# A change to a kernel

A Trainium2 kernel in Tile for eight cores. Each change is traced through the code before it is run; then its result is given, and at the end why.

## The inputs

From the reference program:

~~~python
kernel_name = 'mk_perceiver_d1_seqx_r2_d00bf1'
~~~

The reference program's inputs, by name, type and shape, before any split over the cores:

~~~text
x: bfloat16 [1, 512, 512]
ctx_1024: bfloat16 [1, 8192, 512]
L0_xattn_Wq: bfloat16 [512, 512]
L0_xattn_bq: bfloat16 [512]
L0_xattn_Wk: bfloat16 [512, 512]
L0_xattn_bk: bfloat16 [512]
L0_xattn_Wv: bfloat16 [512, 512]
L0_xattn_bv: bfloat16 [512]
L0_xattn_Wo: bfloat16 [512, 512]
L0_xattn_bo: bfloat16 [512]
L0_attn_W_Q: bfloat16 [512, 512]
L0_attn_W_K: bfloat16 [512, 512]
L0_attn_W_V: bfloat16 [512, 512]
L0_attn_W_O: bfloat16 [512, 512]
L0_attn_q_ln_w: bfloat16 [32]
L0_attn_q_ln_b: bfloat16 [32]
L0_attn_k_ln_w: bfloat16 [32]
L0_attn_k_ln_b: bfloat16 [32]
L0_attn_sparse_W_V: bfloat16 [16, 32, 128]
L0_attn_sparse_W_O: bfloat16 [16, 128, 32]
L0_ffn_Wg: bfloat16 [512, 8]
L0_ffn_W1: bfloat16 [8, 512, 1024]
L0_ffn_b1: bfloat16 [8, 1024]
L0_ffn_W2: bfloat16 [8, 1024, 512]
L0_ffn_b2: bfloat16 [8, 512]
~~~

## The kernel

This version passes the check below. Parts that the changes do not touch are left out, as marked.

~~~python
import concourse.bass as bass
import concourse.tile as tile
from concourse import mybir
from concourse.masks import make_identity
from concourse.kernels.custom_comms.mesh import tile_mesh_allgather_device, tile_mesh_alltoall_device
BF = mybir.dt.bfloat16
F32 = mybir.dt.float32
I32 = mybir.dt.int32
ACT = mybir.ActivationFunctionType
OP = mybir.AluOpType
AX = mybir.AxisListType
PSUM = bass.MemoryType.PSUM
GROUPS = [list(range(8))]
ALL = ("core_a", "core_b", "hbm")
def input_shard_spec():
    return {
        "L0_ffn_W1": (ALL, None, None),
        "L0_ffn_b1": (ALL, None),
        "L0_ffn_W2": (ALL, None, None),
    }
def kernel(tc, ins, outs):
    nc = tc.nc
# ... lines 23 to 26 left out
    V, S, T, G, SY = nc.vector, nc.scalar, nc.tensor, nc.gpsimd, nc.sync
    from contextlib import ExitStack
    with ExitStack() as st:
        cst = st.enter_context(tc.tile_pool(name="cst", bufs=1))
        wk = st.enter_context(tc.tile_pool(name="wk", bufs=2))
        w1p = st.enter_context(tc.tile_pool(name="w1p", bufs=1))
        pp = st.enter_context(tc.tile_pool(name="pp", bufs=4))
        ps_s = st.enter_context(tc.tile_pool(name="ps_s", bufs=3, space=PSUM))
        ps_o = st.enter_context(tc.tile_pool(name="ps_o", bufs=1, space=PSUM))
        ps_m = st.enter_context(tc.tile_pool(name="ps_m", bufs=1, space=PSUM))
        S.preload_act_table_set("natural_log_exp_and_others")
        def mm(o, l, r, start=True, stop=True, tp=None):
            T.matmul(o, lhsT=l, rhs=r, start=start, stop=stop, tile_position=tp)
        xs = cst.tile([128, 4, 512], BF, name="xs", tag="E")
        WkT = cst.tile([128, 4, 512], BF, name="WkT")
        WqT = cst.tile([128, 4, 512], BF, name="WqT")
        WvT = cst.tile([128, 4, 512], BF, name="WvT")
        WoT = cst.tile([128, 4, 512], BF, name="WoT")
        WOT = cst.tile([128, 4, 512], BF, name="WOT")
        ctxT = cst.tile([128, 4, 1024], BF, name="ctxT", tag="A")
        def wload(t, n, lo, hi):
            SY.dma_start_transpose(out=t[:, :, lo * 128:hi * 128], in_=ins[n][lo * 128:hi * 128, :])
        def cload(k):
            SY.dma_start_transpose(out=ctxT[:, :, k * 256:(k + 1) * 256],
                                   in_=ctx[0, bass.ds(pid * 1024 + k * 256, 256), :])
# ... lines 52 to 63 left out
        wT = cst.tile([128, 2, 4, 512], BF, name="wT")
        for i, n in enumerate(("L0_attn_W_Q", "L0_attn_W_K")):
            SY.dma_start_transpose(out=wT[:, i], in_=ins[n][:, :])
        idw = cst.tile([128, 512], BF, name="idw")
        V.memset(idw[:], 0.0)
        idb = cst.tile([128, 128], BF, name="idb")
        make_identity(nc, idb[:])
        eps = cst.tile([128, 1], F32, name="eps")
        G.memset(eps[:], 1e-5)
        tiny = cst.tile([64, 1], F32, name="tiny")
        G.memset(tiny[:], 1e-18)
        rowok = cst.tile([64, 1], BF, name="rowok")
# ... lines 76 to 78 left out
        def col4(name, dram, eng):
            t = cst.tile([128, 4], BF, name=name)
            eng.dma_start(out=t[:], in_=dram.rearrange("(c p) -> p c", p=128))
            f = cst.tile([128, 4], F32, name=name + "f")
            G.tensor_copy(f[:], t[:])
            return f
        bq = col4("bq", ins["L0_xattn_bq"], S)
        ones = cst.tile([128, 128], BF, name="ones")
        G.memset(ones[:], 1.0)
        bvf = col4("bv", ins["L0_xattn_bv"], G)
        blk = cst.tile([128, 128], BF, name="blk")
# ... lines 90 to 92 left out
        zero = cst.tile([128, 32], BF, name="zero")
        G.memset(zero[:], 0.0)
        def ln_stats(xin, n, name):
            st6 = wk.tile([n, 6], F32, name=name + "6")
            V.bn_stats(st6[:], xin)
            mv = wk.tile([n, 2], F32, name=name + "mv")
            V.bn_aggr(mv[:], st6[:])
            rs = wk.tile([n, 1], F32, name=name + "rs")
            S.activation(rs[:], mv[:, 1:2], ACT.Ln, bias=eps[:n])
            S.activation(rs[:], rs[:], ACT.Exp, scale=-0.5)
            return mv, rs
        xnT = cst.tile([128, 4, 512], BF, name="xnT", tag="F")
        qT = cst.tile([128, 4, 512], BF, name="qT", tag="C")
        kT = cst.tile([128, 4, 1024], BF, name="kT", tag="D")
        vN = cst.tile([128, 4, 8, 128], BF, name="vN", tag="B")
        snd = cst.tile([128, 4, 8, 128], BF, name="snd")
        rcv = cst.tile([128, 4, 8, 128], BF, name="rcv")
        rdall = cst.tile([128, 4, 64], F32, name="rdall")
        aT = cst.tile([128, 4, 64], BF, name="aT")
        SC = 32 ** -0.5
        def warm(n, rhs=None):
            p = ps_m.tile([128, 512], F32, name="pm")
            for _ in range(n):
                mm(p[:], idw[:, 0:128], idw[:] if rhs is None else rhs)
        def x_tiles():
            xn = [wk.tile([128, 512], BF, name=f"xn{i % 2}") for i in range(4)]
            warm(7)
            sts = {}
            def apply(i):
                mv, rs = sts[i]
                V.tensor_scalar(xn[i][:], xs[:, i, :], mv[:, 0:1], rs[:], OP.subtract, OP.mult)
                pt = ps_s.tile([128, 4, 128], BF, name="sp")
                for c in range(4):
                    T.transpose(pt[:, c, :], xn[i][:, c * 128:(c + 1) * 128], idb[:])
                if i < 2:
                    warm(1)
                return pt
            pts = {}
            sts[0] = ln_stats(xs[:, 0, :], 128, "lx0")
            sts[1] = ln_stats(xs[:, 1, :], 128, "lx1")
            pts[0] = apply(0)
            sts[2] = ln_stats(xs[:, 2, :], 128, "lx2")
            pts[1] = apply(1)
            S.copy(xnT[:, :, 0:128], pts[0][:])
            sts[3] = ln_stats(xs[:, 3, :], 128, "lx3")
            pts[2] = apply(2)
            S.copy(xnT[:, :, 128:256], pts[1][:])
            pts[3] = apply(3)
            V.tensor_copy(xnT[:, :, 256:384], pts[2][:])
            S.copy(xnT[:, :, 384:512], pts[3][:])
        def q_unit(g, pool=ps_m, nm="pm"):
            p = pool.tile([128, 512], F32, name=nm)
            for c in range(4):
                mm(p[:], WqT[:, c, g * 128:(g + 1) * 128], xnT[:, c, :], c == 0, c == 3)
            if g == 0:
                S.activation(qT[:, g, 0:256], p[:, 0:256], ACT.Identity, bias=bq[:, g:g + 1])
                V.tensor_scalar(qT[:, g, 256:512], p[:, 256:512], bq[:, g:g + 1], 0.0, OP.add, OP.bypass)
            else:
                V.tensor_scalar(qT[:, g, :], p[:], bq[:, g:g + 1], 0.0, OP.add, OP.bypass)
        def k_unit(g, hf, lo=0, hi=512, eng="V"):
            ks = slice(hf * 512 + lo, hf * 512 + hi)
            p = ps_m.tile([128, hi - lo], F32, name="pm")
            for c in range(4):
                mm(p[:], WkT[:, c, g * 128:(g + 1) * 128], ctxT[:, c, ks], c == 0, c == 3)
            if eng == "S":
                S.copy(kT[:, g, ks], p[:])
            else:
                V.tensor_copy(kT[:, g, ks], p[:])
        def v_unit(g, lo, hi):
            p = ps_m.tile([128, hi - lo, 128], F32, name="pm")
            for kt in range(lo, hi):
                for c in range(4):
                    mm(p[:, kt - lo, :], ctxT[:, c, kt * 128:(kt + 1) * 128], WvT[:, c, g * 128:(g + 1) * 128], c == 0, c == 3)
            V.tensor_copy(vN[:, g, lo:hi, :], p[:])
        def combine(g):
            p = ps_m.tile([128, 128], F32, name="pm")
            for r in range(8):
                mm(p[:], idb[:], rcv[:, g, r, :], r == 0, r == 7)
            V.reciprocal(rdall[:, g, :], p[:, 64:128])
            V.tensor_tensor(aT[:, g, :], p[:, 0:64], rdall[:, g, :], OP.mult)
        xo = cst.tile([64, 512], BF, name="xo")
        SY.dma_start(out=xo[:], in_=x[0, bass.ds(pid * 64, 64), :])
        bor = cst.tile([1, 512], BF, name="bor")
        SY.dma_start(out=bor[0:1, :], in_=ins["L0_xattn_bo"][:].rearrange("(o d) -> o d", o=1))
        wv = cst.tile([128, 4, 512], BF, name="wv")
        SY.dma_start(out=wv[:], in_=ins["L0_attn_W_V"].rearrange("(g p) d -> p g d", p=128))
        aff = cst.tile([128, 4], BF, name="aff")
# ... lines 180 to 182 left out
        afff = cst.tile([128, 4], F32, name="afff")
        G.tensor_scalar(afff[:, 0:2], aff[:, 0:2], SC, 0.0, OP.mult, OP.bypass)
        G.tensor_copy(afff[:, 2:4], aff[:, 2:4])
        swv = cst.tile([128, 16, 128], BF, name="swv")
        for h in range(4):
            SY.dma_start(out=swv[32 * h:32 * h + 32], in_=ins["L0_attn_sparse_W_V"].rearrange("h j k -> j h k"))
        swo = cst.tile([128, 16, 32], BF, name="swo")
        SY.dma_start(out=swo[:], in_=ins["L0_attn_sparse_W_O"].rearrange("h k d -> k h d"))
        wg = cst.tile([128, 4, 8], BF, name="wg")
        SY.dma_start(out=wg[:], in_=ins["L0_ffn_Wg"].rearrange("(c p) e -> p c e", p=128))
        w1 = cst.tile([128, 4, 1024], BF, name="w1")
        SY.dma_start(out=w1[:], in_=ins["L0_ffn_W1"][0].rearrange("(c p) h -> p c h", p=128))
        w2 = cst.tile([128, 8, 512], BF, name="w2")
        SY.dma_start(out=w2[:], in_=ins["L0_ffn_W2"][0].rearrange("(c p) h -> p c h", p=128))
        b1 = cst.tile([128, 8], BF, name="b1")
        SY.dma_start(out=b1[:], in_=ins["L0_ffn_b1"][0].rearrange("(c p) -> p c", p=128))
        b1f = cst.tile([128, 8], F32, name="b1f")
        G.tensor_copy(b1f[:], b1[:])
        b2 = cst.tile([8, 512], BF, name="b2")
        SY.dma_start(out=b2[:], in_=ins["L0_ffn_b2"][:, :])
        bvr = cst.tile([128, 4, 64], BF, name="bvr")
        for c in range(4):
            G.tensor_scalar(bvr[:, c, :], ones[:, 0:64], bvf[:, c:c + 1], 0.0, OP.mult, OP.bypass)
        U = cst.tile([128, 4, 256], BF, name="U")
        vwb = cst.tile([128, 4, 16], BF, name="vwb")
        owT = cst.tile([128, 32], BF, name="owT")
        Mt = cst.tile([64, 8, 512], BF, name="Mt", tag="B")
        G.memset(vwb[:], 0.0)
        G.memset(owT[:], 0.0)
        pool_work = []
        def halve(src, dst, w):
            pool_work.append(lambda w=w: G.tensor_tensor(dst[:, :, 0:w], src[:, :, 0:w], src[:, :, w:2 * w], OP.add))
            while w > 1:
                w //= 2
                pool_work.append(lambda w=w: G.tensor_tensor(dst[:, :, 0:w], dst[:, :, 0:w], dst[:, :, w:2 * w], OP.add))
        vh = w1p.tile([128, 16, 64], F32, name="below")
        halve(swv[:], vh, 64)
        def fold_v():
            for h in range(4):
                hs = slice(32 * h, 32 * h + 32)
                G.tensor_scalar(vwb[hs, h, :], vh[hs, :, 0], 1.0 / 128, 0.0, OP.mult, OP.bypass)
        pool_work.append(fold_v)
        for i in range(2):
            wh = wT[:, i].rearrange("p c (h d) -> p (c h) d", d=32)
            wm = w1p.tile([128, 64, 16], F32, name=f"wm{i}", tag=("z", "junk")[i])
# ... lines 228 to 233 left out
        def u_unit(c0):
            p = ps_m.tile([128, 2, 4, 64], F32, name="pm")
            for c in range(2):
                for g in range(4):
                    mm(p[:, c, g, :], wv[:, g, (c0 + c) * 128:(c0 + c + 1) * 128], vwb[:].rearrange("p b h -> p (b h)"))
            V.tensor_copy(U[:, c0:c0 + 2, :], p[:].rearrange("p c g h -> p c (g h)"))
        def ow_unit():
            p = ps_m.tile([128, 16], F32, name="pm")
            for j in range(4):
                for h in range(16):
                    mm(p[32 * j:32 * j + 32, h:h + 1], swo[:, h, :], ones[:, 0:1], tp=(0, 32 * j))
            V.tensor_scalar(owT[:, 0:16], p[:], 1.0 / 128, 0.0, OP.mult, OP.bypass)
        def m_unit(r0):
            p = ps_s.tile([64, 2, 512], F32, name="sp")
            for r in (r0, r0 + 1):
                for b in range(2):
                    c, j = divmod(2 * r + b, 4)
                    js = slice(32 * j, 32 * j + 32)
                    mm(p[32 * b:32 * b + 32, r - r0, :], owT[js, :], WOT[js, c, :], tp=(32 * j, 32 * b))
            S.copy(Mt[:, r0:r0 + 2, :], p[:])
        slots = {(0, 0): lambda: (k_unit(0, 0, 256, 512), v_unit(0, 0, 2)), (0, 1): lambda: k_unit(0, 1),
                 (0, 2): lambda: v_unit(0, 2, 4), (0, 3): lambda: q_unit(1), (0, 4): lambda: v_unit(0, 4, 8),
                 (0, 5): lambda: k_unit(1, 0), (0, 6): lambda: v_unit(1, 0, 4), (0, 7): lambda: k_unit(1, 1),
                 (1, 0): lambda: v_unit(1, 4, 8)}
        for g in range(1, 4):
            n = g + 1
            if g < 3:
                for i, u in enumerate((lambda n=n: q_unit(n), lambda n=n: k_unit(n, 0), lambda n=n: k_unit(n, 1),
                                       lambda n=n: v_unit(n, 0, 4), lambda n=n: v_unit(n, 4, 8))):
                    slots[g, 2 + i] = u
                slots[g, 7] = lambda g=g: combine(g - 1)
            else:
                for i, u in enumerate((lambda: u_unit(0), lambda: u_unit(2), lambda: combine(2))):
                    slots[g, 2 + i] = u
        slots[2, 0] = ow_unit
        sps, Ps, st8 = {}, {}, {}
        def scores(t):
            g, kt = divmod(t, 8)
            sps[t] = [ps_s.tile([128, 2, 512], F32, name="sp") for _ in range(2)]
            for j in range(4):
                r0 = 32 * j
                mm(sps[t][j // 2][:, j % 2, :], kT[r0:r0 + 32, g, kt * 128:(kt + 1) * 128], qT[r0:r0 + 32, g, :], tp=(r0, 0))
        def exps(t):
            Ps[t] = pp.tile([128, 4, 512], BF, name="P")
            for hp in range(2):
                S.activation(Ps[t][:, 2 * hp:2 * hp + 2, :], sps[t][hp][:], ACT.Exp, scale=SC)
        def dsum(src, first, last):
            for j in range(4):
                r0 = 32 * j
                mm(st8["pd"][r0:r0 + 32, :], ones[:, 0:32], src[:, j, :], first, last, tp=(0, r0))
        def values(t):
            g, kt = divmod(t, 8)
            if kt == 0:
                st8["po"] = ps_o.tile([128, 512], F32, name="po")
            for j in range(4):
                r0 = 32 * j
                mm(st8["po"][r0:r0 + 32, :], vN[:, g, kt, r0:r0 + 32], Ps[t][:, j, :], kt == 0, kt == 7, tp=(0, r0))
            if g == 3 and kt == 6:
                st8["pd"] = ps_m.tile([128, 512], F32, name="pm")
                dsum(st8["acc"], True, False)
                dsum(Ps[t], False, False)
            elif kt == 7:
                if g < 3:
                    st8["pd"] = ps_m.tile([128, 512], F32, name="pm")
                    dsum(Ps[t - 1], True, False)
                    dsum(st8["acc"], False, False)
                dsum(Ps[t], False, True)
                sv = st8["pd"][:].rearrange("p (s t) -> p s t", s=8)
                if g == 3:
                    S.copy(snd[:, g, :, 64:128], sv)
                else:
                    V.tensor_copy(snd[:, g, :, 64:128], sv)
                V.tensor_copy(snd[:, g, :, 0:64], st8["po"][:].rearrange("p (s t) -> p s t", s=8))
                tile_mesh_alltoall_device(tc, rcv[:, g], snd[:, g], replica_groups=GROUPS)
        def accumulate(t):
            kt = t % 8
            if kt == 1:
                st8["acc"] = w1p.tile([128, 4, 512], BF, name="acc")
                V.tensor_tensor(st8["acc"][:], Ps[t - 1][:], Ps[t][:], OP.add)
            elif 1 < kt < 6:
                V.tensor_tensor(st8["acc"][:], st8["acc"][:], Ps[t][:], OP.add)
        with tc.manual_schedule(engines={mybir.EngineType.PE, mybir.EngineType.Activation, mybir.EngineType.DVE}):
            x_tiles()
        PEQ = tc.manual_schedule(engines={mybir.EngineType.PE})
# ... lines 318 to 321 left out
        for t in range(32):
# ... lines 323 to 325 left out
            if 1 < t < 31:
                values(t - 2)
            if t == 30:
                values(29)
            if t == 31:
                values(30)
            u = slots.get(divmod(t, 8))
            if u:
                u()
# ... lines 335 to 342 left out
        xb = ps_o.tile([64, 512], F32, name="po")
# ... lines 344 to 349 left out
        combine(3)
        mm(xb[:], aT[:, 3, :], WoT[:, 3, :], False, True)
        warm(4)
        def carry(src, name):
            hi = cst.tile([64, 512], BF, name=name + "hi")
            S.copy(hi[:], src[:])
            lo = cst.tile([64, 512], BF, name=name + "lo")
            V.tensor_tensor(lo[:], src[:], hi[:], OP.subtract)
            return hi, lo
        def resume(hi, lo):
            nb = ps_o.tile([64, 512], F32, name="po")
            mm(nb[:], idb[:64, :64], hi[:], True, False)
            mm(nb[:], idb[:64, :64], lo[:], False, False)
            return nb
        def norm_T(src, name, mine):
            mv, rs = ln_stats(src[:], 64, name)
            xc = w1p.tile([64, 512], BF, name="xc")
            V.tensor_scalar(xc[:], src[:], mv[:, 0:1], rs[:], OP.subtract, OP.mult)
            pt = ps_m.tile([128, 4, 64], BF, name="pm")
            for c in range(4):
                T.transpose(pt[:, c, :], xc[:, c * 128:(c + 1) * 128], idb[:64, :64])
            V.tensor_copy(mine[:], pt[:])
        x1T = cst.tile([128, 4, 64], BF, name="x1T")
        qk = w1p.tile([128, 2, 4, 64], BF, name="qk")
        rstd = w1p.tile([128, 2, 256], F32, name="rstd")
        def head_norm(i):
            p2 = ps_s.tile([128, 2, 512], F32, name="sp")
            pq = p2[:, 0, 0:256]
            for g in range(4):
                for c in range(4):
                    mm(pq[:, g * 64:(g + 1) * 64], wT[:, i, c, g * 128:(g + 1) * 128], x1T[:, c, :], c == 0, c == 3)
            sq = wk.tile([128, 256], BF, name="sq")
            S.activation(sq[:], pq, ACT.Square)
            return pq, p2[:, 1, 0:256], sq
        def head_norm2(i, pq, pv, sq):
            mm(pv, blk[:], sq[:])
            S.activation(rstd[:, i], pv, ACT.Ln, bias=eps[:])
            S.activation(rstd[:, i], rstd[:, i], ACT.Exp, scale=-0.5)
            o = qk[:, i].rearrange("p g t -> p (g t)")
            V.scalar_tensor_tensor(o, pq, afff[:, 2 * i:2 * i + 1], rstd[:, i], OP.mult, OP.mult)
            if i == 0:
                V.tensor_scalar(o, o, afff[:, 1:2], 0.0, OP.add, OP.bypass)
        norm_T(xb, "l1", x1T)
        jr = w1p.tile([128, 256], BF, name="jr")
        ok2 = w1p.tile([128, 2], F32, name="ok2")
        rda = rdall[:].rearrange("p g t -> p (g t)")
        hk = head_norm(1)
        V.scalar_tensor_tensor(jr[:], rda, 1e-20, rda, OP.max, OP.is_equal, accum_out=ok2[:, 0:1])
        V.scalar_tensor_tensor(jr[:], rda, 1e20, rda, OP.min, OP.is_equal, accum_out=ok2[:, 1:2])
        okc = w1p.tile([128, 2], BF, name="okc")
        V.tensor_scalar(okc[:], ok2[:], 255.5, 0.0, OP.is_ge, OP.bypass)
        head_norm2(1, *hk)
        pf = ps_m.tile([1, 2], F32, name="pm")
        mm(pf[:], ones[:, 0:1], okc[:])
        fl2 = w1p.tile([1, 2], F32, name="fl2")
        V.tensor_copy(fl2[:], pf[:])
        flag1 = w1p.tile([1, 1], I32, name="flag1")
        V.tensor_scalar(flag1[:], fl2[:, 0:1], fl2[:, 1:2], 255.5, OP.add, OP.is_le)
        ENG1 = [mybir.EngineType.DVE, mybir.EngineType.Activation, mybir.EngineType.PE, mybir.EngineType.SP, mybir.EngineType.Pool]
        bad1 = nc.values_load(flag1[0:1, 0:1], engines=ENG1, min_val=0, max_val=1)
        with tc.If(bad1 > 0):
            qo = w1p.tile([128, 4, 64], BF, name="qo")
            SY.dma_start(out=qo[:], in_=qT[:, :, bass.ds(pid * 64, 64)])
            mo, mn, den, cr, rs16 = (w1p.tile([64, 16], F32, name=f"f{i}") for i in range(5))
            num = w1p.tile([64, 512], F32, name="z")
# ... lines 415 to 417 left out
            W = pp.tile([128, 4, 512], BF, name="P")
            sS = pp.tile([64, 8, 128], F32, name="P")
            Pb = pp.tile([64, 16, 128], BF, name="P")
            PT = pp.tile([128, 2048], BF, name="P")[:, 0:1024].rearrange("p (h q) -> p h q", h=16)
            cn, cT = W[:, 0], W[:, 1].rearrange("p (c k) -> p c k", c=4)
            kc, vc = W[:, 2].rearrange("p (c k) -> p c k", c=4), W[:, 3]
            with tc.For_i(0, 8192, 128) as k0:
                SY.dma_start(out=cn, in_=ctx[0, bass.ds(k0, 128), :])
                pt = ps_m.tile([128, 4, 128], BF, name="pm")
# ... lines 427 to 429 left out
                pk = ps_m.tile([128, 4, 128], F32, name="pm")
# ... lines 431 to 434 left out
                pv = ps_m.tile([128, 512], F32, name="pm")
# ... lines 436 to 438 left out
                ss = [ps_s.tile([64, 2, 4, 128], F32, name="sp") for _ in range(2)]
# ... lines 440 to 456 left out
                pt = ps_m.tile([128, 16, 64], BF, name="pm")
# ... lines 458 to 460 left out
                po = ps_s.tile([64, 16, 32], F32, name="sp")
# ... lines 462 to 468 left out
            ab = w1p.tile([64, 512], BF, name="xc")
            V.tensor_tensor(ab[:].rearrange("p (g j d) -> p j g d", g=4, j=4), num[:].rearrange("p (j g d) -> p j g d", j=4, g=4),
                            den[:].rearrange("p (j g) -> p j g", j=4).unsqueeze(3).broadcast_to([64, 4, 4, 32]), OP.mult)
            pt = ps_m.tile([128, 4, 64], BF, name="pm")
# ... lines 473 to 481 left out
            norm_T(xb, "l1", x1T)
            head_norm2(1, *head_norm(1))
        kE = cst.tile([128, 4, 8, 64], BF, name="kE", tag="E")
        tile_mesh_allgather_device(tc, kE[:], qk[:, 1], "R p g t -> S p g R t", replica_groups=GROUPS)
        p = ps_m.tile([64, 256], F32, name="pm")
        for c in range(4):
            mm(p[:], x1T[:, c, :], U[:, c, :], c == 0, c == 3)
        vm = cst.tile([64, 256], BF, name="vm")
        V.tensor_copy(vm[:], p[:])
        vE = cst.tile([128, 4, 272], BF, name="vE")
        G.memset(vE[:, :, 256:272], 0.0)
        tile_mesh_allgather_device(tc, vE[:, :, 0:256], vm[:], "R (a t) f -> S (R a) t f", {"t": 4, "a": 16}, replica_groups=GROUPS)
        head_norm2(0, *head_norm(0))
        x1c = carry(xb, "x1")
        warm(4)
        zt_ = ps_s.tile([64, 512], F32, name="sp")
        dt_ = ps_m.tile([64, 512], F32, name="pm")
        zn, dn = zt_[:], dt_[:]
# ... lines 500 to 502 left out
        P2 = [pp.tile([128, 2, 16, 64], BF, name="P") for _ in range(2)]
        def ptile(tp):
            for hp in range(2):
                sp = ps_s.tile([128, 2, 512], F32, name="sp")
                for t2 in range(2):
                    for g in range(4):
                        for j2 in range(2):
                            j = 2 * hp + j2
                            js = slice(32 * j, 32 * j + 32)
                            o = t2 * 256 + g * 64
                            mm(sp[:, j2, o:o + 64], kE[js, g].rearrange("p r t -> p (r t)")[:, 2 * tp + t2::4], qk[js, 0, g, :], tp=(32 * j, 0))
                Pv = P2[tp][:].rearrange("p t (g j) q -> p j (t g) q", j=4)[:, 2 * hp:2 * hp + 2]
                S.activation(Pv, sp[:].rearrange("p j (x q) -> p j x q", q=64), ACT.Exp)
        def ztile(t):
            P = P2[t // 2][:, t % 2]
            for h in range(16):
                for b in range(2):
                    bs = slice(32 * b, 32 * b + 32)
                    mm(zn[bs, 32 * h:32 * h + 32], vE[:, t, 16 * h:16 * h + 32], P[:, h, bs], False, t == 3 and h == 15, tp=(0, 32 * b))
        def dtile(t):
            for b in range(2):
                bs = slice(32 * b, 32 * b + 32)
                mm(dn[bs], ones[:, 0:32], P2[t // 2][:, t % 2, :, bs], t == 0, t == 3, tp=(0, 32 * b))
# ... lines 526 to 530 left out
        rd = w1p.tile([64, 512], F32, name="rd2")
        S.activation(rd[:], dn, ACT.Ln)
        S.activation(rd[:], rd[:], ACT.Exp, scale=-1.0)
        okd2 = w1p.tile([64, 2], F32, name="okd2")
        jr2 = w1p.tile([64, 512], BF, name="junk2")
        dsb = w1p.tile([64, 512], F32, name="below")
        V.tensor_copy(dsb[:], dn)
        V.scalar_tensor_tensor(jr2[:], dsb[:], 1e-15, dsb[:], OP.max, OP.is_equal, accum_out=okd2[:, 0:1])
        V.scalar_tensor_tensor(jr2[:], dsb[:], 1e15, dsb[:], OP.min, OP.is_equal, accum_out=okd2[:, 1:2])
        okd = w1p.tile([64, 1], F32, name="okd")
        V.tensor_tensor(okd[:], okd2[:, 0:1], okd2[:, 1:2], OP.add)
        ok = w1p.tile([64, 2], BF, name="ok")
        V.tensor_scalar(ok[:, 0:1], okd[:], 1023.5, 0.0, OP.is_ge, OP.bypass)
        z = w1p.tile([64, 512], F32, name="z")
        V.tensor_tensor(z[:], zn, rd[:], OP.mult)
        _c = [0]
        def col(n=1):
            _c[0] += 1
            return w1p.tile([64, n], F32, name=f"c{_c[0]}")
        NW = 24
        iot, mv, sd, tA, nB, cA, sB, u, r, f, t2, tN, D = (col(*a) for a in ((NW + 1,), (2,), (), (2,), (2,), (2,), (2,), (), (), (), (), (), (2,)))
        G.iota(iot[:], [[1, NW + 1]], 0, 0, allow_small_or_imprecise_dtypes=True)
        junk = w1p.tile([64, 512], F32, name="junk")
        junk2 = w1p.tile([64, 512], BF, name="junk2")
# ... lines 555 to 559 left out
        TGT = 116.0
        def pair(i, lo, width, mean, floor, dst):
            V.scalar_tensor_tensor(tA[:, i:i + 1], sd[:], lo, mean, OP.mult, OP.add)
            V.scalar_tensor_tensor(nB[:, i:i + 1], sd[:], -width, tA[:, i:i + 1], OP.mult, OP.subtract)
            S.activation(junk2[:], z[:], ACT.Sign, bias=nB[:, i:i + 1], accum_out=sB[:, i:i + 1])
            V.tensor_scalar(junk[:], z[:], tA[:, i:i + 1], 0.0, OP.is_ge, OP.add, accum_out=cA[:, i:i + 1])
            V.tensor_scalar(D[:, i:i + 1], sd[:], width, 0.0, OP.mult, OP.bypass)
            V.scalar_tensor_tensor(u[:], sB[:, i:i + 1], -0.5, cA[:, i:i + 1], OP.mult, OP.add)
            V.tensor_scalar(u[:], u[:], 256.0, floor, OP.subtract, OP.max)
            V.reciprocal(r[:], u[:])
            V.scalar_tensor_tensor(f[:], cA[:, i:i + 1], TGT, r[:], OP.subtract, OP.mult)
            V.scalar_tensor_tensor(dst, f[:], D[:, i:i + 1], tA[:, i:i + 1], OP.mult, OP.add)
        pair(0, 0.5, 0.38, mv[:, 0:1], 10.0, t2[:])
        pair(1, -0.05, 0.1, t2[:], 13.0, tN[:])
        for r0 in range(0, 8, 2):
            m_unit(r0)
        cnt = col()
        V.tensor_scalar(junk[:], z[:], tN[:], 0.0, OP.is_ge, OP.add, accum_out=cnt[:])
        below = w1p.tile([64, 512], F32, name="below")
        V.scalar_tensor_tensor(below[:], junk[:], -3e38, z[:], OP.mult, OP.add)
        srt = col(NW + 1)
        V.max(srt[:, 1:9], below[:])
        pos, hot, thr, dev, miss = col(), col(NW + 1), col(), col(), col()
        V.tensor_scalar(pos[:], cnt[:], -1.0, 128.0, OP.mult, OP.add)
        V.tensor_scalar(dev[:], pos[:], -0.5 * NW, 0.0, OP.add, OP.bypass)
        V.tensor_tensor(dev[:], dev[:], dev[:], OP.mult)
        V.tensor_scalar(ok[:, 1:2], dev[:], 0.25 * NW * NW + 0.5, 0.0, OP.is_le, OP.bypass)
        pf2 = ps_m.tile([1, 2], F32, name="pm")
        mm(pf2[:, 0:1], ok[:, 0:1], ones[0:64, 0:1])
        mm(pf2[:, 1:2], ok[:, 1:2], rowok[:])
        V.match_replace(junk[:], srt[:, 1:9], below[:], -3e38)
        V.max(srt[:, 9:17], junk[:])
        fl = w1p.tile([1, 2], F32, name="fl")
        V.tensor_copy(fl[:], pf2[:])
        flag = w1p.tile([1, 2], I32, name="flag")
        V.tensor_scalar(flag[:, 0:1], fl[:, 0:1], 63.5, 0.0, OP.is_le, OP.bypass)
        V.tensor_scalar(flag[:, 1:2], fl[:, 0:1], fl[:, 1:2], 95.5, OP.add, OP.is_le)
        V.tensor_copy(srt[:, 0:1], tN[:])
        V.match_replace(below[:], srt[:, 9:17], junk[:], -3e38)
        V.max(srt[:, 17:25], below[:])
        V.scalar_tensor_tensor(hot[:], iot[:], pos[:], srt[:], OP.is_equal, OP.mult, accum_out=thr[:])
        zrow = cst.tile([64, 8, 64], BF, name="zrow")
# ... lines 602 to 607 left out
        with tc.If(bad2 > 0):
            with tc.If(badd > 0):
                zt = ps_s.tile([64, 512], F32, name="sp")
                with tc.For_i(0, 4, 1) as g:
                    qg = wk.tile([128, 64], BF, name="qg")
                    V.tensor_copy(qg[:], qk[:, 0].rearrange("p g t -> p (g t)")[:, bass.ds(g * 64, 64)])
                    kg = wk.tile([128, 512], BF, name="xn0")
                    V.tensor_copy(kg[:], kE[:].rearrange("p g r t -> p (g r t)")[:, bass.ds(g * 512, 512)])
                    vg = wk.tile([128, 4, 80], BF, name="vg")
                    V.tensor_copy(vg[:], vE[:, :, bass.ds(g * 64, 80)])
                    for j in range(4):
                        js = slice(32 * j, 32 * j + 32)
                        sp = ps_s.tile([64, 512], F32, name="sp")
                        mm(sp[:], qg[js, :], kg[js, :], tp=(32 * j, 0))
                        nm, dh = wk.tile([64, 1], F32, name="nm"), wk.tile([64, 1], F32, name="dh")
                        V.tensor_reduce(nm[:], sp[:], AX.X, OP.max)
                        V.tensor_scalar(nm[:], nm[:], -1.0, 0.0, OP.mult, OP.bypass)
                        Pf = pp.tile([64, 512], F32, name="P")
                        S.activation(Pf[:], sp[:], ACT.Exp, bias=nm[:], accum_out=dh[:])
                        V.reciprocal(dh[:], dh[:])
                        Pn = pp.tile([64, 512], BF, name="P")
                        V.tensor_scalar(Pn[:], Pf[:], dh[:], 0.0, OP.mult, OP.bypass)
                        pt = ps_m.tile([128, 4, 64], BF, name="pm")
                        for t in range(4):
                            T.transpose(pt[:, t, :], Pn[:, t::4], idb[:64, :64])
                        PT = wk.tile([128, 4, 64], BF, name="PT")
# ... lines 634 to 646 left out
        zall = cst.tile([64, 8, 64], BF, name="zall")
        tile_mesh_alltoall_device(tc, zall[:], zrow[:], replica_groups=GROUPS)
        xb = resume(*x1c)
        warm(6)
        for rr in range(8):
            mm(xb[:], zall[:, rr, :], Mt[:, rr, :], False, rr == 7)
        warm(5)
        x2m = cst.tile([128, 4, 64], BF, name="x2m")
        norm_T(xb, "l2", x2m)
        x2e = cst.tile([128, 4, 8, 64], BF, name="x2e", tag="F")
        tile_mesh_allgather_device(tc, x2e[:], x2m[:], "R p c t -> S p c R t", replica_groups=GROUPS)
        p = ps_m.tile([64, 8], F32, name="pm")
        for c in range(4):
            mm(p[:], x2m[:, c, :], wg[:, c, :], c == 0, c == 3)
        x2c = carry(xb, "x2")
        lg = wk.tile([64, 8], F32, name="lg")
        V.tensor_copy(lg[:], p[:])
        warm(6)
        m8 = wk.tile([64, 8], F32, name="m8")
        V.max(m8[:], lg[:])
        nm1 = wk.tile([64, 1], F32, name="nm1")
        V.tensor_scalar(nm1[:], m8[:, 0:1], -1.0, 0.0, OP.mult, OP.bypass)
        gt = wk.tile([64, 8], F32, name="gt")
        S.activation(gt[:], lg[:], ACT.Exp, bias=nm1[:])
        mk = wk.tile([64, 8], F32, name="mk")
        V.tensor_scalar(mk[:], lg[:], m8[:, 1:2], 0.0, OP.is_ge, OP.bypass)
        V.tensor_tensor(gt[:], gt[:], mk[:], OP.mult)
        gs = wk.tile([64, 1], F32, name="gs")
        V.tensor_reduce(gs[:], gt[:], AX.X, OP.add)
        V.reciprocal(gs[:], gs[:])
        gw = wk.tile([64, 8], BF, name="gw")
        V.tensor_scalar(gw[:], gt[:], gs[:], 0.0, OP.mult, OP.bypass)
        gsel = w1p.tile([64, 4, 8, 16], BF, name="gsel")
# ... lines 680 to 682 left out
        gS = cst.tile([128, 4, 64], BF, name="gS")
        gT = cst.tile([8, 64], BF, name="gT")
        def gate_T():
            pt = ps_m.tile([128, 5, 64], BF, name="pm")
            for i in range(4):
                T.transpose(pt[:, i, :], gsel[:, i].rearrange("t e a -> t (e a)"), idb[:64, :64])
            T.transpose(pt[0:8, 4, :], gw[:], idb[:64, :64])
            V.tensor_copy(gS[:], pt[:, 0:4, :])
            V.tensor_copy(gT[:], pt[0:8, 4, :])
        hT = cst.tile([128, 8, 4, 8, 16], BF, name="hT", tag="B")
        for m in range(8):
            p = ps_s.tile([128, 512], F32, name="sp")[:]
# ... lines 695 to 702 left out
            if m == 3:
                gate_T()
            if m == 6:
                xb = resume(*x2c)
                mm(xb[:], gT[:], b2[:], False, False)
        ys = cst.tile([128, 4, 512], BF, name="ys", tag="C")
        yr = cst.tile([128, 4, 512], BF, name="yr", tag="D")
        for i in range(4):
            p = ps_s.tile([128, 512], F32, name="sp")[:]
# ... lines 712 to 724 left out
        for i in range(4):
            mm(xb[:], gS[:, i, :], yr[:, i, :], False, i == 3)
        PEQ.__exit__(None, None, None)
        fo = cst.tile([64, 512], BF, name="fo")
        V.tensor_copy(fo[:, 0:256], xb[:, 0:256])
        S.copy(fo[:, 256:512], xb[:, 256:512])
        fa = cst.tile([64, 8, 512], BF, name="fa", tag="A")
# ... lines 732 to 734 left out
~~~

## The check

Each version is built for the chip and then run in the instruction-level simulator with its race detector on. The run must end, and the outputs must be finite and agree with the reference within bounds. A version can fail by a data race, a semaphore race, a deadlock, NaN or inf, wrong values, a read of memory that it has not written, or a refusal by the build. The simulator fills memory that was never written with NaN and refuses most reads of bytes that still belong to an earlier tile. Tile gives a tile its slot at its first write; tiles of one tag take their slots in the order in which the code first writes them, while other ready work may be reordered; a deadlock over slots is found when the kernel is built.

## Change 1, to the kernel above

~~~diff
--- before.py
+++ after.py
@@ -108,10 +108,11 @@
         snd = cst.tile([128, 4, 8, 128], BF, name="snd")
         rcv = cst.tile([128, 4, 8, 128], BF, name="rcv")
         rdall = cst.tile([128, 4, 64], F32, name="rdall")
+        ok2 = cst.tile([128, 4], F32, name="ok2")
         aT = cst.tile([128, 4, 64], BF, name="aT")
         SC = 32 ** -0.5
-        def warm(n, rhs=None):
-            p = ps_m.tile([128, 512], F32, name="pm")
+        def warm(n, rhs=None, pool=None):
+            p = (pool or ps_m).tile([128, 512], F32, name="sp" if pool else "pm")
             for _ in range(n):
                 mm(p[:], idw[:, 0:128], idw[:] if rhs is None else rhs)
         def x_tiles():
@@ -124,7 +125,7 @@
                 pt = ps_s.tile([128, 4, 128], BF, name="sp")
                 for c in range(4):
                     T.transpose(pt[:, c, :], xn[i][:, c * 128:(c + 1) * 128], idb[:])
-                if i < 2:
+                if i != 2:
                     warm(1)
                 return pt
             pts = {}
@@ -170,6 +171,12 @@
                 mm(p[:], idb[:], rcv[:, g, r, :], r == 0, r == 7)
             V.reciprocal(rdall[:, g, :], p[:, 64:128])
             V.tensor_tensor(aT[:, g, :], p[:, 0:64], rdall[:, g, :], OP.mult)
+            for lo, src in ((0, rdall[:, 0:3]), (2, rdall[:, 3:4])):
+                if g == 2 + lo // 2:
+                    src = src.rearrange("p g t -> p (g t)")
+                    jr = wk.tile([128, 192], BF, name="jr")[:, 0:src.shape[1]]
+                    V.scalar_tensor_tensor(jr, src, 1e-20, src, OP.max, OP.is_equal, accum_out=ok2[:, lo:lo + 1])
+                    V.scalar_tensor_tensor(jr, src, 1e20, src, OP.min, OP.is_equal, accum_out=ok2[:, lo + 1:lo + 2])
         xo = cst.tile([64, 512], BF, name="xo")
         SY.dma_start(out=xo[:], in_=x[0, bass.ds(pid * 64, 64), :])
         bor = cst.tile([1, 512], BF, name="bor")
@@ -255,17 +262,14 @@
                  (0, 2): lambda: v_unit(0, 2, 4), (0, 3): lambda: q_unit(1), (0, 4): lambda: v_unit(0, 4, 8),
                  (0, 5): lambda: k_unit(1, 0), (0, 6): lambda: v_unit(1, 0, 4), (0, 7): lambda: k_unit(1, 1),
                  (1, 0): lambda: v_unit(1, 4, 8)}
-        for g in range(1, 4):
+        for g in range(1, 3):
             n = g + 1
-            if g < 3:
-                for i, u in enumerate((lambda n=n: q_unit(n), lambda n=n: k_unit(n, 0), lambda n=n: k_unit(n, 1),
-                                       lambda n=n: v_unit(n, 0, 4), lambda n=n: v_unit(n, 4, 8))):
-                    slots[g, 2 + i] = u
-                slots[g, 7] = lambda g=g: combine(g - 1)
-            else:
-                for i, u in enumerate((lambda: u_unit(0), lambda: u_unit(2), lambda: combine(2))):
-                    slots[g, 2 + i] = u
-        slots[2, 0] = ow_unit
+            for i, u in enumerate((lambda n=n: q_unit(n), lambda n=n: k_unit(n, 0), lambda n=n: k_unit(n, 1),
+                                   lambda n=n: v_unit(n, 0, 4), lambda g=g: combine(g - 1), lambda n=n: v_unit(n, 4, 8))):
+                slots[divmod(8 * g + 3 + i, 8)] = u
+        slots[1, 1] = ow_unit
+        for i, u in enumerate((lambda: u_unit(0), lambda: u_unit(2), lambda: combine(2), lambda: warm(2))):
+            slots[3, 3 + i] = u
         sps, Ps, st8 = {}, {}, {}
         def scores(t):
             g, kt = divmod(t, 8)
@@ -277,10 +281,6 @@
             Ps[t] = pp.tile([128, 4, 512], BF, name="P")
             for hp in range(2):
                 S.activation(Ps[t][:, 2 * hp:2 * hp + 2, :], sps[t][hp][:], ACT.Exp, scale=SC)
-        def dsum(src, first, last):
-            for j in range(4):
-                r0 = 32 * j
-                mm(st8["pd"][r0:r0 + 32, :], ones[:, 0:32], src[:, j, :], first, last, tp=(0, r0))
         def values(t):
             g, kt = divmod(t, 8)
             if kt == 0:
@@ -288,29 +288,25 @@
             for j in range(4):
                 r0 = 32 * j
                 mm(st8["po"][r0:r0 + 32, :], vN[:, g, kt, r0:r0 + 32], Ps[t][:, j, :], kt == 0, kt == 7, tp=(0, r0))
-            if g == 3 and kt == 6:
-                st8["pd"] = ps_m.tile([128, 512], F32, name="pm")
-                dsum(st8["acc"], True, False)
-                dsum(Ps[t], False, False)
-            elif kt == 7:
-                if g < 3:
-                    st8["pd"] = ps_m.tile([128, 512], F32, name="pm")
-                    dsum(Ps[t - 1], True, False)
-                    dsum(st8["acc"], False, False)
-                dsum(Ps[t], False, True)
-                sv = st8["pd"][:].rearrange("p (s t) -> p s t", s=8)
-                if g == 3:
-                    S.copy(snd[:, g, :, 64:128], sv)
-                else:
-                    V.tensor_copy(snd[:, g, :, 64:128], sv)
-                V.tensor_copy(snd[:, g, :, 0:64], st8["po"][:].rearrange("p (s t) -> p s t", s=8))
-                tile_mesh_alltoall_device(tc, rcv[:, g], snd[:, g], replica_groups=GROUPS)
+            if g == 3 and kt == 7:
+                denominators(t, True)
+        def denominators(t, late=False):
+            g = t // 8
+            pd = ps_m.tile([128, 512], F32, name="pm")
+            for i, src in enumerate((st8["acc"], Ps[t])):
+                for j in range(4):
+                    mm(pd[32 * j:32 * j + 32, :], ones[:, 0:32], src[:, j, :], i == 0, i == 1, tp=(0, 32 * j))
+            pov = st8["po"][:].rearrange("p (s t) -> p s t", s=8)
+            sv = pd[:].rearrange("p (s t) -> p s t", s=8)
+            V.tensor_copy(snd[:, g, :, 0:64], pov)
+            (S.copy if late else V.tensor_copy)(snd[:, g, :, 64:128], sv)
+            tile_mesh_alltoall_device(tc, rcv[:, g], snd[:, g], replica_groups=GROUPS)
         def accumulate(t):
             kt = t % 8
             if kt == 1:
                 st8["acc"] = w1p.tile([128, 4, 512], BF, name="acc")
                 V.tensor_tensor(st8["acc"][:], Ps[t - 1][:], Ps[t][:], OP.add)
-            elif 1 < kt < 6:
+            elif 1 < kt < 7:
                 V.tensor_tensor(st8["acc"][:], st8["acc"][:], Ps[t][:], OP.add)
         with tc.manual_schedule(engines={mybir.EngineType.PE, mybir.EngineType.Activation, mybir.EngineType.DVE}):
             x_tiles()
@@ -323,12 +319,12 @@
             exps(t)
             if t < 31:
                 scores(t + 1)
+            if t % 8 == 2 and t > 2:
+                denominators(t - 3)
             if 1 < t < 31:
                 values(t - 2)
-            if t == 30:
-                values(29)
-            if t == 31:
-                values(30)
+            if t > 29:
+                values(t - 1)
             u = slots.get(divmod(t, 8))
             if u:
                 u()
@@ -349,7 +345,7 @@
             mm(xb[:], aT[:, g, :], WoT[:, g, :], False, False)
         combine(3)
         mm(xb[:], aT[:, 3, :], WoT[:, 3, :], False, True)
-        warm(4)
+        warm(5, pool=ps_s)
         def carry(src, name):
             hi = cst.tile([64, 512], BF, name=name + "hi")
             S.copy(hi[:], src[:])
@@ -372,12 +368,14 @@
         x1T = cst.tile([128, 4, 64], BF, name="x1T")
         qk = w1p.tile([128, 2, 4, 64], BF, name="qk")
         rstd = w1p.tile([128, 2, 256], F32, name="rstd")
+        def project(i, pq):
+            for g in range(4):
+                for c in range(4):
+                    mm(pq[:, g * 64:(g + 1) * 64], wT[:, i, c, g * 128:(g + 1) * 128], x1T[:, c, :], c == 0, c == 3)
         def head_norm(i):
             p2 = ps_s.tile([128, 2, 512], F32, name="sp")
             pq = p2[:, 0, 0:256]
-            for g in range(4):
-                for c in range(4):
-                    mm(pq[:, g * 64:(g + 1) * 64], wT[:, i, c, g * 128:(g + 1) * 128], x1T[:, c, :], c == 0, c == 3)
+            project(i, pq)
             sq = wk.tile([128, 256], BF, name="sq")
             S.activation(sq[:], pq, ACT.Square)
             return pq, p2[:, 1, 0:256], sq
@@ -390,21 +388,22 @@
             if i == 0:
                 V.tensor_scalar(o, o, afff[:, 1:2], 0.0, OP.add, OP.bypass)
         norm_T(xb, "l1", x1T)
-        jr = w1p.tile([128, 256], BF, name="jr")
-        ok2 = w1p.tile([128, 2], F32, name="ok2")
-        rda = rdall[:].rearrange("p g t -> p (g t)")
         hk = head_norm(1)
-        V.scalar_tensor_tensor(jr[:], rda, 1e-20, rda, OP.max, OP.is_equal, accum_out=ok2[:, 0:1])
-        V.scalar_tensor_tensor(jr[:], rda, 1e20, rda, OP.min, OP.is_equal, accum_out=ok2[:, 1:2])
-        okc = w1p.tile([128, 2], BF, name="okc")
-        V.tensor_scalar(okc[:], ok2[:], 255.5, 0.0, OP.is_ge, OP.bypass)
+        hq = head_norm(0)
+        oks = w1p.tile([128, 1], F32, name="oks")
+        okc = w1p.tile([128, 1], BF, name="okc")
+        V.tensor_reduce(oks[:], ok2[:], AX.X, OP.add)
+        V.tensor_scalar(okc[:], oks[:], 511.5, 0.0, OP.is_ge, OP.bypass)
+        pf = ps_m.tile([1, 1], F32, name="pm")
+        mm(pf[:], okc[:], ones[:, 0:1])
         head_norm2(1, *hk)
-        pf = ps_m.tile([1, 2], F32, name="pm")
-        mm(pf[:], ones[:, 0:1], okc[:])
-        fl2 = w1p.tile([1, 2], F32, name="fl2")
-        V.tensor_copy(fl2[:], pf[:])
+        pvm = ps_m.tile([64, 256], F32, name="pm")
+        for c in range(4):
+            mm(pvm[:], x1T[:, c, :], U[:, c, :], c == 0, c == 3)
+        vm = cst.tile([64, 256], BF, name="vm")
+        S.copy(vm[:], pvm[:])
         flag1 = w1p.tile([1, 1], I32, name="flag1")
-        V.tensor_scalar(flag1[:], fl2[:, 0:1], fl2[:, 1:2], 255.5, OP.add, OP.is_le)
+        V.tensor_scalar(flag1[:], pf[:], 127.5, 0.0, OP.is_le, OP.bypass)
         ENG1 = [mybir.EngineType.DVE, mybir.EngineType.Activation, mybir.EngineType.PE, mybir.EngineType.SP, mybir.EngineType.Pool]
         bad1 = nc.values_load(flag1[0:1, 0:1], engines=ENG1, min_val=0, max_val=1)
         with tc.If(bad1 > 0):
@@ -481,19 +480,20 @@
                 mm(xb[:], aT[:, g, :], WoT[:, g, :], False, g == 3)
             norm_T(xb, "l1", x1T)
             head_norm2(1, *head_norm(1))
+            project(0, hq[0])
+            S.activation(hq[2][:], hq[0], ACT.Square)
+            pvm = ps_m.tile([64, 256], F32, name="pm")
+            for c in range(4):
+                mm(pvm[:], x1T[:, c, :], U[:, c, :], c == 0, c == 3)
+            V.tensor_copy(vm[:], pvm[:])
         kE = cst.tile([128, 4, 8, 64], BF, name="kE", tag="E")
         tile_mesh_allgather_device(tc, kE[:], qk[:, 1], "R p g t -> S p g R t", replica_groups=GROUPS)
-        p = ps_m.tile([64, 256], F32, name="pm")
-        for c in range(4):
-            mm(p[:], x1T[:, c, :], U[:, c, :], c == 0, c == 3)
-        vm = cst.tile([64, 256], BF, name="vm")
-        V.tensor_copy(vm[:], p[:])
+        head_norm2(0, *hq)
         vE = cst.tile([128, 4, 272], BF, name="vE")
         G.memset(vE[:, :, 256:272], 0.0)
         tile_mesh_allgather_device(tc, vE[:, :, 0:256], vm[:], "R (a t) f -> S (R a) t f", {"t": 4, "a": 16}, replica_groups=GROUPS)
-        head_norm2(0, *head_norm(0))
         x1c = carry(xb, "x1")
-        warm(4)
+        warm(4, pool=ps_s)
         zt_ = ps_s.tile([64, 512], F32, name="sp")
         dt_ = ps_m.tile([64, 512], F32, name="pm")
         zn, dn = zt_[:], dt_[:]
@@ -531,16 +531,12 @@
         rd = w1p.tile([64, 512], F32, name="rd2")
         S.activation(rd[:], dn, ACT.Ln)
         S.activation(rd[:], rd[:], ACT.Exp, scale=-1.0)
-        okd2 = w1p.tile([64, 2], F32, name="okd2")
-        jr2 = w1p.tile([64, 512], BF, name="junk2")
-        dsb = w1p.tile([64, 512], F32, name="below")
-        V.tensor_copy(dsb[:], dn)
-        V.scalar_tensor_tensor(jr2[:], dsb[:], 1e-15, dsb[:], OP.max, OP.is_equal, accum_out=okd2[:, 0:1])
-        V.scalar_tensor_tensor(jr2[:], dsb[:], 1e15, dsb[:], OP.min, OP.is_equal, accum_out=okd2[:, 1:2])
-        okd = w1p.tile([64, 1], F32, name="okd")
-        V.tensor_tensor(okd[:], okd2[:, 0:1], okd2[:, 1:2], OP.add)
-        ok = w1p.tile([64, 2], BF, name="ok")
-        V.tensor_scalar(ok[:, 0:1], okd[:], 1023.5, 0.0, OP.is_ge, OP.bypass)
+        dsb = w1p.tile([64, 512], F32, name="dsb")
+        S.copy(dsb[:], dn)
+        dcl = w1p.tile([64, 512], F32, name="dcl")
+        G.tensor_scalar(dcl[:], dsb[:], 1e-15, 1e15, OP.max, OP.min)
+        deq = w1p.tile([64, 512], BF, name="deq")
+        G.tensor_tensor(deq[:], dcl[:], dsb[:], OP.subtract)
         z = w1p.tile([64, 512], F32, name="z")
         V.tensor_tensor(z[:], zn, rd[:], OP.mult)
         _c = [0]
@@ -571,8 +567,18 @@
             V.scalar_tensor_tensor(dst, f[:], D[:, i:i + 1], tA[:, i:i + 1], OP.mult, OP.add)
         pair(0, 0.5, 0.38, mv[:, 0:1], 10.0, t2[:])
         pair(1, -0.05, 0.1, t2[:], 13.0, tN[:])
+        hold = cst.tile([128, 512], BF, name="hold")
+        G.memset(hold[:], 0.0)
+        V.tensor_copy(hold[0:64, 0:1], tN[:])
+        pe_ = ps_m.tile([128, 1], F32, name="pm")
+        for c in range(4):
+            mm(pe_[:], deq[:, c * 128:(c + 1) * 128], ones[0:64, 0:1], c == 0, c == 3)
+        okx = w1p.tile([128, 1], BF, name="okx")
+        V.tensor_scalar(okx[:], pe_[:], 0.0, 0.0, OP.is_equal, OP.bypass)
+        warm(1, hold[:])
         for r0 in range(0, 8, 2):
             m_unit(r0)
+        warm(6)
         cnt = col()
         V.tensor_scalar(junk[:], z[:], tN[:], 0.0, OP.is_ge, OP.add, accum_out=cnt[:])
         below = w1p.tile([64, 512], F32, name="below")
@@ -583,17 +589,19 @@
         V.tensor_scalar(pos[:], cnt[:], -1.0, 128.0, OP.mult, OP.add)
         V.tensor_scalar(dev[:], pos[:], -0.5 * NW, 0.0, OP.add, OP.bypass)
         V.tensor_tensor(dev[:], dev[:], dev[:], OP.mult)
-        V.tensor_scalar(ok[:, 1:2], dev[:], 0.25 * NW * NW + 0.5, 0.0, OP.is_le, OP.bypass)
+        ok = w1p.tile([64, 1], BF, name="ok")
+        V.tensor_scalar(ok[:], dev[:], 0.25 * NW * NW + 0.5, 0.0, OP.is_le, OP.bypass)
         pf2 = ps_m.tile([1, 2], F32, name="pm")
-        mm(pf2[:, 0:1], ok[:, 0:1], ones[0:64, 0:1])
-        mm(pf2[:, 1:2], ok[:, 1:2], rowok[:])
+        mm(pf2[:, 0:1], okx[:], ones[:, 0:1])
+        mm(pf2[:, 1:2], ok[:], rowok[:])
+        warm(6)
         V.match_replace(junk[:], srt[:, 1:9], below[:], -3e38)
         V.max(srt[:, 9:17], junk[:])
         fl = w1p.tile([1, 2], F32, name="fl")
         V.tensor_copy(fl[:], pf2[:])
         flag = w1p.tile([1, 2], I32, name="flag")
-        V.tensor_scalar(flag[:, 0:1], fl[:, 0:1], 63.5, 0.0, OP.is_le, OP.bypass)
-        V.tensor_scalar(flag[:, 1:2], fl[:, 0:1], fl[:, 1:2], 95.5, OP.add, OP.is_le)
+        V.tensor_scalar(flag[:, 0:1], fl[:, 0:1], 127.5, 0.0, OP.is_le, OP.bypass)
+        V.tensor_scalar(flag[:, 1:2], fl[:, 0:1], fl[:, 1:2], 159.5, OP.add, OP.is_le)
         V.tensor_copy(srt[:, 0:1], tN[:])
         V.match_replace(below[:], srt[:, 9:17], junk[:], -3e38)
         V.max(srt[:, 17:25], below[:])
@@ -647,10 +655,9 @@
         zall = cst.tile([64, 8, 64], BF, name="zall")
         tile_mesh_alltoall_device(tc, zall[:], zrow[:], replica_groups=GROUPS)
         xb = resume(*x1c)
-        warm(6)
         for rr in range(8):
             mm(xb[:], zall[:, rr, :], Mt[:, rr, :], False, rr == 7)
-        warm(5)
+        warm(4, pool=ps_s)
         x2m = cst.tile([128, 4, 64], BF, name="x2m")
         norm_T(xb, "l2", x2m)
         x2e = cst.tile([128, 4, 8, 64], BF, name="x2e", tag="F")
@@ -661,7 +668,7 @@
         x2c = carry(xb, "x2")
         lg = wk.tile([64, 8], F32, name="lg")
         V.tensor_copy(lg[:], p[:])
-        warm(6)
+        warm(6, pool=ps_s)
         m8 = wk.tile([64, 8], F32, name="m8")
         V.max(m8[:], lg[:])
         nm1 = wk.tile([64, 1], F32, name="nm1")
@@ -700,11 +707,6 @@
                 V.tensor_scalar(ho, p, b1f[:, m:m + 1], 0.0, OP.add, OP.max)
             else:
                 S.activation(ho, p, ACT.Relu, bias=b1f[:, m:m + 1])
-            if m == 3:
-                gate_T()
-            if m == 6:
-                xb = resume(*x2c)
-                mm(xb[:], gT[:], b2[:], False, False)
         ys = cst.tile([128, 4, 512], BF, name="ys", tag="C")
         yr = cst.tile([128, 4, 512], BF, name="yr", tag="D")
         for i in range(4):
@@ -722,6 +724,9 @@
                 lo = 0 if i == 2 else 3
                 tile_mesh_alltoall_device(tc, yr[:, lo:i + 1].rearrange("p i d -> p (i d)"), ys[:, lo:i + 1].rearrange("p i d -> p (i d)"),
                                           "R (S a) f -> S (R a) f", replica_groups=GROUPS)
+        gate_T()
+        xb = resume(*x2c)
+        mm(xb[:], gT[:], b2[:], False, False)
         for i in range(4):
             mm(xb[:], gS[:, i, :], yr[:, i, :], False, i == 3)
         PEQ.__exit__(None, None, None)
~~~

### Trace

**Step 1. The hunks in order.**
- `ok2` moves to `cst` as [128, 4]; `warm` gains a pool argument, so some warm-ups take a `ps_s` slot, tag `sp`.
- `apply` also warms at i = 3.
- `combine` computes range flags for g = 2 and g = 3, with `jr` from `wk`.
- - The `slots` table is rebuilt: `combine(2)`, `ow_unit` and `u_unit` move, and `warm(2)` is added.
- `dsum` becomes `denominators`, called at t % 8 == 2, t > 2; `acc` also takes kt = 6.
- `hq = head_norm(0)` runs before the first `If`; `pf` shrinks to [1, 1]; `pvm`/`vm` move before it and are recomputed inside.
- - The `dn` check moves to Scalar and GpSimd (`dsb`, `dcl`, `deq`), with `okx` on Vector and thresholds 127.5 and 159.5.
- `hold` and more warm-ups are added; `gate_T` and `resume(*x2c)` move behind the second FFN loop.

**Step 2. PSUM budget.** `ps_s` is 3 slots × 2 banks, `ps_o` 1 and `ps_m` 1, eight banks in all. A `warm` on `ps_s` allocates [128, 512] under the existing tag `sp`, so the total stays at eight. Nothing reads its result, and PE alone writes it.

**Step 3. The slots.** g = 1: t = 11 `q_unit(2)`, 12 and 13 `k_unit(2, ·)`, 14 `v_unit(2,0,4)`, 15 `combine(0)`, 16 `v_unit(2,4,8)`. g = 2: t = 19 to 24 likewise, `combine(1)` at 23 and `v_unit(3,4,8)` at 24. `scores(16)` is issued at t = 15, after q at 11 and k at 12. `values(20)`, the first use of kt = 4 of g = 2, is at t = 22, after 16. `(1,0)` keeps `v_unit(1,4,8)` and `(1,1)` was free. `u_unit` at 27 and 28 reads `vwb`, folded by `pool_work`; its popping lines are left out, but the use only moves later. `ow_unit` at t = 9 needs `swo` and the `owT` memset, both written above in program order.

**Step 4. Lifetime of `po`, `Ps` and `snd`.** At t = 10 the order is `exps(10)`, `scores(11)`, `denominators(7)`, `values(8)`. Does `st8["po"]` still name group 0? `values(8)` is what replaces it, and it comes after, so yes. `ps_o` has one slot: the new `po` waits for the copy into `snd`, which needs only `values(7)`, issued at t = 9. `Ps[10]` takes the place of `Ps[6]`; `Ps[7]` is displaced by `Ps[11]` at t = 11, after its last reader was issued. The same holds at t = 18 (`denominators(15)`) and t = 26 (`denominators(23)`). `combine(0)`, `(1)` and `(2)` come at 15, 23 and 29, each after its send.

**Step 5. Does `st8["acc"]` still name group 0 at t = 10?** It is replaced by `accumulate` with kt == 1, argument 9. The call is in the left-out lines after `u()`. Called as `accumulate(t)` at the end of trip 9, it would give group 1's partial sum to `denominators(7)`; called one trip behind, the name is still right, since `denominators(t - 3)` precedes it in trip 10. The deciding line is not printed, so this remains a risk and not a finding. By count, `acc` holds kt 0 to 6 and `Ps[t]` adds kt 7, eight terms as before. For g = 3 `values(31)` calls `denominators(31, True)`, with no later group to displace `acc`.

**Step 6. Tail values.** t = 30 runs `values(28)` and `values(29)`; t = 31 runs `values(30)`. `values(31)` lies in left-out lines that the diff leaves alone. Each tile is covered once. In `pd`, the i loop is outermost, so each 32-partition quadrant gets one start and then one accumulation; the Trainium skill's PSUM page makes quadrants of one bank independent zero regions.

**Step 7. `ok2`.** `combine(2)` writes columns 0 and 1 over 192 elements, with `rdall[:, 0:3]` written by combines 0, 1 and 2. `combine(3)` writes columns 2 and 3 over 64. The sum is 192 + 192 + 64 + 64 = 512 against 511.5, and all four columns are written before `tensor_reduce`. `okc` summed over 128 partitions gives 128 against 127.5. These agree.

**Step 8. `pf` then `pvm`, both in one-slot `ps_m`.** `mm(pvm)` needs `pf` released, and its reader `V.tensor_scalar(flag1[:], pf[:], ...)` is written later. Is this a cycle? `flag1` depends on `pf` alone. Only PE is held to code order here, so Vector may read `pf` while PE waits. No path leads from `pvm` to `flag1`. The same holds for `pf2` before `warm(6)`: `fl` needs `pf2`, and the Vector ops before it need `srt`, `junk` and `below`, none of them behind that warm-up. For `pe_`, `okx` frees the slot before `warm(1, hold[:])`.

**Step 9. `hq` held across the `If`.** Its `p2` keeps one of three `sp` slots and its `sq` one of two in `wk`. `hk`'s pair is released after `head_norm2(1, *hk)`. Inside, `ss` takes the two remaining `sp` slots and `po` needs one of them back. The lines between are left out, but the printed roles put the `ss` reads (scores) before `PT` and `po`. `head_norm(1)` then needs one `sp` and one `sq`, both available. If the branch is taken, `project(0, hq[0])` and the Square rewrite `hq` from the new `x1T`, and `vm` is rewritten too; `head_norm2(0, *hq)` follows for both paths.

**Step 10. The `dn` check.** `S.copy(dsb[:], dn)` brings PSUM to SBUF, so GpSimd only sees SBUF, as the Trainium skill's GPSIMD page requires. In-range data gives `deq` = 0. `pe_` sums [64, 128] slices against `ones[0:64, 0:1]` in four accumulations; `okx` is 1 on 128 partitions. `pf2[:, 0:1]` becomes 128, replacing 64, so 63.5 becomes 127.5, and 95.5 + 64 = 159.5. The two matmuls into `pf2` are each complete single groups on different columns; the second start clears bits and leaves data.

**Step 11. New tiles.** `dsb` and `dcl` are 2 KiB each, `deq` and `hold` 1 KiB: small growth. `hold` is fully memset before the copy of `tN` into column 0, so `warm(1, hold[:])` reads written bytes. `ok` is now [64, 1] and its only printed readers use it so.

**Step 12. The FFN move.** `gS` and `gT` are read only in the final matmuls, and the new `xb` only in the copies into `fo`, among printed lines. `gate_T` reads `gsel` and `gw`, both written earlier, and `resume` needs `ps_o`, freed by `carry(xb, "x2")` and `norm_T`.

**Step 13. Weighing.** No printed line leads to a failure. The riskiest access is the read of `st8["acc"]` and `st8["po"]` in `denominators(t - 3)`; the placement ahead of `values(t - 2)` closes it for `po`, while for `acc` the call is unseen and would give wrong values if it ran early. Next is the `ps_s` pressure inside the first `If`. A pass is expected.

Verdict before the run: it passes the check (chance of passing: 68 in 100).

### Result

The version deadlocked.

~~~text
concourse.bass_interp.DeadlockException: Deadlock detected!
Tile sp_1401 (needed by I-1358, BassTileLoopBlock from kernel.py::423) is waiting for a slot of tag 'sp' (without tag= or offset=, a tile's tag is its name) of pool 'ps_s' (bufs=3); only 1 of that tag's slots is held (by sp_1290), but this control-flow block can't start until as many are free as its body uses.
If the tiles on a line above must be live at the same time, raise bufs= for their tag or give some of them another tag.
Core 0, ins I-1469, InstReciprocal from kernel.py::467 deadlocked waiting for instruction I-1431, InstTensorTensor from kernel.py::455 to complete in instruction I-1469
Core 0, ins I-1471, InstTensorTensor from kernel.py::469 deadlocked waiting for instruction I-1469, InstReciprocal from kernel.py::467 to complete in instruction I-1471
Core 0, ins I-1471, InstTensorTensor from kernel.py::469 deadlocked waiting for instruction I-1468, InstTensorTensor from kernel.py::466 to complete in instruction I-1471
Core 0, ins I-1473, InstMatmult from kernel.py::473 deadlocked waiting for instruction I-1471, InstTensorTensor from kernel.py::469 to complete in instruction I-1473
Core 0, ins I-1473, InstMatmult from kernel.py::473 deadlocked waiting for instruction I-1358, BassTileLoopBlock from kernel.py::423 to start in instruction I-1473
Core 0, ins I-1473, InstMatmult from kernel.py::473 deadlocked waiting for instruction I-1433, InstMatmult from kernel.py::458 to start in instruction I-1473
Core 0, ins I-1474, InstMatmult from kernel.py::473 deadlocked waiting for instruction I-1471, InstTensorTensor from kernel.py::469 to complete in instruction I-1474
Core 0, ins I-1474, InstMatmult from kernel.py::473 deadlocked waiting for instruction I-1473, InstMatmult from kernel.py::473 to start in instruction I-1474
Core 0, ins I-1474, InstMatmult from kernel.py::473 deadlocked waiting for instruction I-1433, InstMatmult from kernel.py::458 to start in instruction I-1474
[cut]
~~~

## Trying a fix

The loop block I-1358, the `For_i` over `k0`, cannot start: `sp_1401` needs an `sp` slot and `sp_1290` holds one of three. Before the loop, `hk` has been consumed, so the holder is likely the `p2` of `hq = head_norm(0)`, which the change placed ahead of the `If` and reads after it. The body prints two `ss` tiles and `po`, all `sp`: three slots for the block, two free. Step 9 counted `po` as reusing an `ss` slot, but the block wants its full count at its start. The I-1469, I-1471, I-1473 and I-1474 lines wait behind it. A repair that keeps the early `hq` in one of the three `sp` slots must leave the body at two. Moving `po` to `ps_m`, whose last printed tile before it is `pt`, keeps the early `hq`. The other printed `If` comes after `hq` has been consumed.

~~~diff
--- before.py
+++ after.py
@@ -458,5 +458,5 @@
                     T.transpose(pt[:, h, :], Pb[:, h, :], idb[:64, :64])
                 V.tensor_copy(PT, pt[:])
-                po = ps_s.tile([64, 16, 32], F32, name="sp")
+                po = ps_m.tile([64, 16, 32], F32, name="pm")
                 for j in range(4):
                     for g in range(4):
~~~

The loop then prints two `sp` tiles beside the held `hq`, three in all. `po` has 16 × 32 fp32 values, 2 KiB, exactly the one `pm` bank. It waits for `pt` to be copied into `PT`, which likely happens in the left-out lines before it, and is likely read before the next `pm` tile. Remaining risks are a hidden `sp` or `pm` tile in those lines, and the unseen `accumulate` call on `acc`. A pass is more likely than not. Chance of passing: 80 in 100.

The patched version passed the check.

The pass confirms that two `sp` tiles in the loop body fit beside `hq`, and that no tile in the left-out lines prevents it. The hunk itself prints `V.tensor_copy(PT, pt[:])` just before `po`, as the try guessed. Nothing printed shows whether the run took the arm on `bad1`, so the pass bears out that the loop can be placed, and need not bear out the values that the arm computes. It was not run on a chip. The patch cures the fault and keeps the early `hq`; it gives up a separate slot for `po`, which now takes turns with `pt` and the others in `ps_m`. "The other printed `If`" is wrong: two follow, on `bad2` and `badd`.

## Why change 1 failed

The rule comes from the message: a control-flow block starts only when as many slots of a tag are free as its body uses and does not already hold. The slot of `hq` cannot be freed first. `project(0, hq[0])` uses it in the arm, after the loop, and `head_norm2(0, *hq)` uses it after the join, so loop and slot wait for each other.

Before the change `head_norm(0)` stood after the `If`, so all three slots were available to the loop once `hk` was done.

On a chip. The build stops while the instructions are being ordered, so no program exists and nothing reaches a chip.

The trace in hindsight. Step 9 went wrong. It found the held slot and counted the rest: "`ss` takes the two remaining `sp` slots and `po` needs one of them back". It then assumed that `po` could reuse a slot inside the loop once the scores were read, and closed on an inferred order of reads. A loop block is not admitted tile by tile, so that order could not help.

Step 13 ranked this place only second, and its "No printed line leads to a failure" is false: the three `sp` tiles of the loop body and the uses of `hq` are all printed. Step 5's doubt about `st8["acc"]` was settled by the patched version: it leaves `denominators(t - 3)` and `accumulate` as they were, and its values agreed with the reference. The recounts of `ok2` (512), `okx` (128) and the flag bound 159.5 hold.

To carry over. When a change makes a tile live across a control-flow block such as this `For_i`, add its slot to all the slots of that tag that the body uses, and compare the sum with `bufs=` as a requirement at the block's start. Tiles of the body may take turns in a slot, as the `pm` tiles do in their only one, but a slot that the body uses and does not already hold must be free at the start even if an earlier tile of the body could have lent its own: here the three `sp` tiles asked for all three slots.
